# Attention pipeline of the two-layer conditioned block: score banks for the first and last trips, the bank of the first feed-forward transpose, and the order of Vector and GpSimd work

A Trainium2 kernel in raw Bass, reviewed for correctness before it was run.

## The reference

~~~python
import numpy as np
import jax
import jax.numpy as jnp
def _softmax(x, axis=-1):
    return jax.nn.softmax(x, axis=axis)
def _gelu(x):
    return jax.nn.gelu(x, approximate=True)
def _silu(x):
    return jax.nn.silu(x)
def _sigmoid(x):
    return jax.nn.sigmoid(x)
def _layernorm(x, axis=-1, eps=1e-05):
    m = jnp.mean(x, axis=axis, keepdims=True)
    v = jnp.var(x, axis=axis, keepdims=True)
    return (x - m) / jnp.sqrt(v + eps)
def _scatter_add(tgt, idx, src, axis=0):
    return tgt.at[idx].add(src)
def _segment_sum(src, seg, n):
    return jax.ops.segment_sum(src, seg, n)
kernel_name = 'mk_cond_seq_d2_seqx_r4_4ecc62'
def setup_inputs(seed: int=0):
    np.random.seed(seed)
    _w = jnp.asarray
    def _rec_inputs():
        import jax
        import jax.numpy as jnp
        _rk = jax.random.key(seed)
        x = -0.000125 + 0.9999 * jax.random.normal(jax.random.fold_in(_rk, 1), (16, 256, 256), jnp.float32)
        _lenS = 256 - jax.random.randint(jax.random.fold_in(_rk, 7), (16,), 0, max(1, 256 // 4) + 1, jnp.int32)
        _lenS2 = 256 - jax.random.randint(jax.random.fold_in(_rk, 8), (16,), 0, max(1, 256 // 4) + 1, jnp.int32)
        cond_1024 = 0.00782532 + 1.00527 * jax.random.normal(jax.random.fold_in(_rk, 11), (16, 256), jnp.float32)
        _validS = jnp.arange(256)[None, :] < _lenS[:, None]
        _validS2 = jnp.arange(256)[None, :] < _lenS2[:, None]
        _causal = jnp.tril(jnp.ones((256, 256), dtype=bool))
        mask_BxS_bf1 = jnp.ones((16, 256), dtype=bool)
        return (x, cond_1024, mask_BxS_bf1)
    x, cond_1024, mask_BxS_bf1 = _rec_inputs()
    def _L0_cond_setup():
        import jax, jax.numpy as jnp
        import numpy as np
        EPS_RMS = 1e-06
        EPS_Q = 1e-05
        def _weight_quant(w):
            scale = 1.0 / jnp.clip(jnp.mean(jnp.abs(w)), EPS_Q)
            wq = jnp.clip(jnp.round(w * scale), -1.0, 1.0) / scale
            return w + jax.lax.stop_gradient(wq - w)
        def _activation_quant(x):
            scale = 127.0 / jnp.clip(jnp.max(jnp.abs(x), axis=-1, keepdims=True), EPS_Q)
            xq = jnp.clip(jnp.round(x * scale), -128.0, 127.0) / scale
            return x + jax.lax.stop_gradient(xq - x)
        def _rmsnorm(x, weight):
            inv = jax.lax.rsqrt(jnp.mean(x * x, axis=-1, keepdims=True) + EPS_RMS)
            return x * inv * weight
        key = jax.random.key(seed)
        k1, k2, k3 = jax.random.split(key, 3)
        B, S, D, CD = (8, 1024, 256, 256)
        x = jax.random.normal(k1, (B, S, D), dtype=jnp.float32)
        c = jax.random.normal(k2, (B, CD), dtype=jnp.float32)
        w_proj = jax.random.normal(k3, (2 * D, CD), dtype=jnp.float32) * 0.02
        b_proj = jnp.zeros((2 * D,), dtype=jnp.float32)
        rms_weight = jnp.ones((D,), dtype=jnp.float32)
        return {'x': x, 'c': c, 'w_proj': w_proj, 'b_proj': b_proj, 'rms_weight': rms_weight}
    _L0_cond_all = _L0_cond_setup()
    _L0_cond_in = {k: v for k, v in _L0_cond_all.items() if k in ('w_proj', 'b_proj', 'rms_weight')}
    del _L0_cond_all
    def _L1_cond_setup():
        import jax, jax.numpy as jnp
        import numpy as np
        B, S, H, NH = (2, 512, 256, 16)
        HD = H // NH
        ROT = HD // 2
        COND, FF = (256, 4 * H)
        BASE = 10000.0
        EPS = 1e-05
        def _layer_norm(x, g, b):
            mu = jnp.mean(x, axis=-1, keepdims=True)
            var = jnp.mean(jnp.square(x - mu), axis=-1, keepdims=True)
            return (x - mu) * jax.lax.rsqrt(var + EPS) * g + b
        def _ada_norm(x, cond, g, b, w, bw):
            shift, scale = jnp.split(cond @ w + bw, 2, axis=-1)
            return _layer_norm(x, g, b) * (1.0 + scale[:, None, :]) + shift[:, None, :]
        def _rotary_sin_cos(seq_len):
            inv_freq = 1.0 / BASE ** (jnp.arange(ROT, dtype=jnp.float32) / ROT)
            freqs = jnp.arange(seq_len, dtype=jnp.float32)[:, None] * inv_freq[None, :]
            return (jnp.sin(freqs), jnp.cos(freqs))
        def _apply_rotary(x, sin, cos):
            xe, xo = (x[..., ::2], x[..., 1::2])
            re = xe * cos - xo * sin
            ro = xo * cos + xe * sin
            return jnp.stack((re, ro), axis=-1).reshape(x.shape)
        def _split_heads(x):
            b, s, _ = x.shape
            return x.reshape(b, s, NH, HD).transpose(0, 2, 1, 3)
        key = jax.random.key(seed)
        ks = jax.random.split(key, 16)
        w = lambda k, shape: jax.random.normal(k, shape, dtype=jnp.float32) * 0.02
        z = lambda shape: jnp.zeros(shape, dtype=jnp.float32)
        o = lambda shape: jnp.ones(shape, dtype=jnp.float32)
        return {'x': jax.random.normal(ks[0], (B, S, H), dtype=jnp.float32), 'cond': jax.random.normal(ks[1], (B, COND), dtype=jnp.float32), 'attn_mask': jnp.ones((B, S), dtype=bool), 'wq': w(ks[2], (H, H)), 'bq': z((H,)), 'wk': w(ks[3], (H, H)), 'bk': z((H,)), 'wv': w(ks[4], (H, H)), 'bv': z((H,)), 'wo': w(ks[5], (H, H)), 'bo': z((H,)), 'ln1_g': o((H,)), 'ln1_b': z((H,)), 'ada1_w': w(ks[6], (COND, 2 * H)), 'ada1_b': z((2 * H,)), 'ln2_g': o((H,)), 'ln2_b': z((H,)), 'ada2_w': w(ks[7], (COND, 2 * H)), 'ada2_b': z((2 * H,)), 'ff_w1': w(ks[8], (H, FF)), 'ff_b1': z((FF,)), 'ff_w2': w(ks[9], (FF, H)), 'ff_b2': z((H,))}
    _L1_cond_all = _L1_cond_setup()
    _L1_cond_in = {k: v for k, v in _L1_cond_all.items() if k in ('wq', 'bq', 'wk', 'bk', 'wv', 'bv', 'wo', 'bo', 'ln1_g', 'ln1_b', 'ada1_w', 'ada1_b', 'ln2_g', 'ln2_b', 'ada2_w', 'ada2_b', 'ff_w1', 'ff_b1', 'ff_w2', 'ff_b2')}
    del _L1_cond_all
    return {'x': x, 'cond_1024': cond_1024, 'mask_BxS_bf1': mask_BxS_bf1, 'L0_cond_w_proj': _L0_cond_in['w_proj'], 'L0_cond_b_proj': _L0_cond_in['b_proj'], 'L0_cond_rms_weight': _L0_cond_in['rms_weight'], 'L1_cond_wq': _L1_cond_in['wq'], 'L1_cond_bq': _L1_cond_in['bq'], 'L1_cond_wk': _L1_cond_in['wk'], 'L1_cond_bk': _L1_cond_in['bk'], 'L1_cond_wv': _L1_cond_in['wv'], 'L1_cond_bv': _L1_cond_in['bv'], 'L1_cond_wo': _L1_cond_in['wo'], 'L1_cond_bo': _L1_cond_in['bo'], 'L1_cond_ln1_g': _L1_cond_in['ln1_g'], 'L1_cond_ln1_b': _L1_cond_in['ln1_b'], 'L1_cond_ada1_w': _L1_cond_in['ada1_w'], 'L1_cond_ada1_b': _L1_cond_in['ada1_b'], 'L1_cond_ln2_g': _L1_cond_in['ln2_g'], 'L1_cond_ln2_b': _L1_cond_in['ln2_b'], 'L1_cond_ada2_w': _L1_cond_in['ada2_w'], 'L1_cond_ada2_b': _L1_cond_in['ada2_b'], 'L1_cond_ff_w1': _L1_cond_in['ff_w1'], 'L1_cond_ff_b1': _L1_cond_in['ff_b1'], 'L1_cond_ff_w2': _L1_cond_in['ff_w2'], 'L1_cond_ff_b2': _L1_cond_in['ff_b2']}
def reference(x, cond_1024, mask_BxS_bf1, L0_cond_w_proj, L0_cond_b_proj, L0_cond_rms_weight, L1_cond_wq, L1_cond_bq, L1_cond_wk, L1_cond_bk, L1_cond_wv, L1_cond_bv, L1_cond_wo, L1_cond_bo, L1_cond_ln1_g, L1_cond_ln1_b, L1_cond_ada1_w, L1_cond_ada1_b, L1_cond_ln2_g, L1_cond_ln2_b, L1_cond_ada2_w, L1_cond_ada2_b, L1_cond_ff_w1, L1_cond_ff_b1, L1_cond_ff_w2, L1_cond_ff_b2):
    import jax
    import jax.numpy as jnp
    def _L0_cond_ref(x, c, w_proj, b_proj, rms_weight):
        import jax, jax.numpy as jnp
        import numpy as np
        EPS_RMS = 1e-06
        EPS_Q = 1e-05
        def _weight_quant(w):
            scale = 1.0 / jnp.clip(jnp.mean(jnp.abs(w)), EPS_Q)
            wq = jnp.clip(jnp.round(w * scale), -1.0, 1.0) / scale
            return w + jax.lax.stop_gradient(wq - w)
        def _activation_quant(x):
            scale = 127.0 / jnp.clip(jnp.max(jnp.abs(x), axis=-1, keepdims=True), EPS_Q)
            xq = jnp.clip(jnp.round(x * scale), -128.0, 127.0) / scale
            return x + jax.lax.stop_gradient(xq - x)
        def _rmsnorm(x, weight):
            inv = jax.lax.rsqrt(jnp.mean(x * x, axis=-1, keepdims=True) + EPS_RMS)
            return x * inv * weight
        if c.ndim == 2:
            c = c[:, None, :]
        cq = _activation_quant(c)
        wq = _weight_quant(w_proj)
        emb = jnp.einsum('btc,dc->btd', cq, wq) + b_proj
        scale, shift = jnp.split(emb, 2, axis=-1)
        xn = _rmsnorm(x, rms_weight)
        return xn * (1.0 + scale) + shift
    def _L1_cond_ref(x, cond, attn_mask, wq, bq, wk, bk, wv, bv, wo, bo, ln1_g, ln1_b, ada1_w, ada1_b, ln2_g, ln2_b, ada2_w, ada2_b, ff_w1, ff_b1, ff_w2, ff_b2):
        import jax, jax.numpy as jnp
        import numpy as np
        B, S, H, NH = (2, 512, 256, 16)
        HD = H // NH
        ROT = HD // 2
        COND, FF = (256, 4 * H)
        BASE = 10000.0
        EPS = 1e-05
        def _layer_norm(x, g, b):
            mu = jnp.mean(x, axis=-1, keepdims=True)
            var = jnp.mean(jnp.square(x - mu), axis=-1, keepdims=True)
            return (x - mu) * jax.lax.rsqrt(var + EPS) * g + b
        def _ada_norm(x, cond, g, b, w, bw):
            shift, scale = jnp.split(cond @ w + bw, 2, axis=-1)
            return _layer_norm(x, g, b) * (1.0 + scale[:, None, :]) + shift[:, None, :]
        def _rotary_sin_cos(seq_len):
            inv_freq = 1.0 / BASE ** (jnp.arange(ROT, dtype=jnp.float32) / ROT)
            freqs = jnp.arange(seq_len, dtype=jnp.float32)[:, None] * inv_freq[None, :]
            return (jnp.sin(freqs), jnp.cos(freqs))
        def _apply_rotary(x, sin, cos):
            xe, xo = (x[..., ::2], x[..., 1::2])
            re = xe * cos - xo * sin
            ro = xo * cos + xe * sin
            return jnp.stack((re, ro), axis=-1).reshape(x.shape)
        def _split_heads(x):
            b, s, _ = x.shape
            return x.reshape(b, s, NH, HD).transpose(0, 2, 1, 3)
        residual = x
        h = _ada_norm(x, cond, ln1_g, ln1_b, ada1_w, ada1_b)
        q = _split_heads(h @ wq + bq)
        k = _split_heads(h @ wk + bk)
        v = _split_heads(h @ wv + bv)
        sin, cos = _rotary_sin_cos(x.shape[1])
        q = _apply_rotary(q, sin, cos)
        k = _apply_rotary(k, sin, cos)
        scores = jnp.einsum('bhqd,bhkd->bhqk', q, k) / np.sqrt(HD).astype(np.float32)
        scores = jnp.where(attn_mask[:, None, None, :], scores, -jnp.inf)
        attn = jax.nn.softmax(scores, axis=-1)
        out = jnp.einsum('bhqk,bhkd->bhqd', attn, v)
        out = out.transpose(0, 2, 1, 3).reshape(x.shape[0], x.shape[1], H)
        x = residual + out @ wo + bo
        residual = x
        h = _ada_norm(x, cond, ln2_g, ln2_b, ada2_w, ada2_b)
        ff = jax.nn.gelu(h @ ff_w1 + ff_b1, approximate=False) @ ff_w2 + ff_b2
        return residual + ff
    x = _L0_cond_ref(x, cond_1024, L0_cond_w_proj, L0_cond_b_proj, L0_cond_rms_weight)
    x = _L1_cond_ref(x, cond_1024, mask_BxS_bf1, L1_cond_wq, L1_cond_bq, L1_cond_wk, L1_cond_bk, L1_cond_wv, L1_cond_bv, L1_cond_wo, L1_cond_bo, L1_cond_ln1_g, L1_cond_ln1_b, L1_cond_ada1_w, L1_cond_ada1_b, L1_cond_ln2_g, L1_cond_ln2_b, L1_cond_ada2_w, L1_cond_ada2_b, L1_cond_ff_w1, L1_cond_ff_b1, L1_cond_ff_w2, L1_cond_ff_b2)
    return x
_drawn_inputs = setup_inputs
def setup_inputs(seed=0):
    import zlib
    import numpy as np
    out = dict(_drawn_inputs(seed))
    spreads = {'L0_cond_b_proj': (0.0, 0.1),
     'L0_cond_rms_weight': (1.0, 0.2),
     'L1_cond_bq': (0.0, 0.8),
     'L1_cond_bk': (0.0, 0.8),
     'L1_cond_bv': (0.0, 0.273),
     'L1_cond_bo': (0.0, 0.1),
     'L1_cond_ln1_g': (1.0, 0.6),
     'L1_cond_ln1_b': (0.0, 0.771),
     'L1_cond_ada1_b': (0.0, 0.8),
     'L1_cond_ln2_g': (1.0, 0.6),
     'L1_cond_ln2_b': (0.0, 0.73),
     'L1_cond_ada2_b': (0.0, 0.555),
     'L1_cond_ff_b1': (0.0, 0.1),
     'L1_cond_ff_b2': (0.0, 0.1)}
    factors = {'L1_cond_wq': 8.0, 'L1_cond_wk': 8.0}
    for name, (base, spread) in spreads.items():
        noise = np.random.default_rng([zlib.crc32(name.encode()), seed]).standard_normal(out[name].shape)
        drawn = base * np.exp(spread * noise) if base else spread * noise
        out[name] = jnp.asarray(drawn.astype(out[name].dtype))
    for name, factor in factors.items():
        out[name] = (out[name] * factor).astype(out[name].dtype)
    return out
~~~

## The kernel before

This version passed the check below.

Parts that the change does not touch are left out, as marked.

~~~python
from contextlib import ExitStack
import numpy as np
import concourse.bass as bass
from concourse import mybir
F32 = mybir.dt.float32
F32R = mybir.dt.float32r
U8 = mybir.dt.uint8
ACT = mybir.ActivationFunctionType
ALU = mybir.AluOpType
AX = mybir.AxisListType
P = 128
NB, SEQ, D = 16, 256, 256
NH, HD = 16, 16
FF = 1024
NT = SEQ // P
KD = D // P
MF = FF // P
PAIRS = NH // 2
QUADS = NH // 4
STK = 64
VW = 32
EPS_RMS, EPS_LN, EPS_Q = 1e-6, 1e-5, 1e-5
ROUND = 1.5 * 2.0 ** 23
MASKED = 1e30
V_G, V_B, V_ADA, V_BV, V_F1, V_SPLIT, V_SEL = 0, 4, 8, 16, 18, 26, 27
V_ONE = V_SEL + NB
V_N = V_ONE + 1
R_QK, R_O, R_F, R_N = 0, 2 * D, 3 * D, 4 * D
SETUP_COND = 10
SETUP_WSUM = SETUP_COND + 1
SETUP_WQ = SETUP_WSUM + 2 * KD + 7
SETUP_EMB = SETUP_WQ + 4
SETUP_AFF = SETUP_EMB + 4
SETUP_ALL = SETUP_AFF + 5
PE_CT, PE_SUM, PE_EMB, PE_ADA, PE_BIAS = 1, 2, 3, 4, 5
def build(nc, x_in, cond, cond_t, mask, wproj_t, rows48, vecs, bias_row, rope, ident_in,
          wqkv_in, wo_in, ada1_in, ada2_in, w1_in, w2_in, out):
    with ExitStack() as ctx:
        def sb(name, shape, dt=F32):
            return ctx.enter_context(nc.sbuf_tensor(name, shape, dt))
        def pb(name, shape):
            return ctx.enter_context(nc.psum_tensor(name, shape, F32))
        def sem(name):
            return ctx.enter_context(nc.semaphore(name))
        X = sb("X", [P, NB * NT, D])
# ... lines 46 to 139 left out
        bn2_s, mv2_ready, rstd2_s, rstd2_ready, xh2_ready = (sem(n) for n in ("bn2_s", "mv2_ready", "rstd2_s", "rstd2_ready", "xh2_ready"))
        xt2_done, h2_f, h2_hi, h2T_ready, f1_done = (sem(n) for n in ("xt2_done", "h2_f", "h2_hi", "h2T_ready", "f1_done"))
        gelued, g_hi, g_ready, f2_done, y_ready = (sem(n) for n in ("gelued", "g_hi", "g_ready", "f2_done", "y_ready"))
        stored = [sem("stored0"), sem("stored1")]
        def ff_bank(m):
            return (s1, s2)[m // 4][:, m // 2 % 2, m % 2, :]
        def wait(eng, s, value):
            if not isinstance(value, int) or value > 0:
                eng.wait_ge(s, value)
        def pipeline(eng, iteration):
# ... lines 150 to 156 left out
        def live(b):
            return not isinstance(b, int) or 0 <= b < NB
        def first(b):
            return isinstance(b, int) and b == -3
        def last(b):
            return isinstance(b, int) and b == NB - 1
        def feed_forward(eng, iteration):
            for n in range(1, 4):
# ... lines 165 to 170 left out
        block = ctx.enter_context(nc.Block())
        def by(s, per, n):
            return lambda batch: (s, batch * per + n)
        USES = [(0, 1, by(stk_ready[1], 4, 1)), (1, 1, by(stk_ready[1], 4, 2)),
                (2, 1, by(stk_ready[1], 4, 3)), (0, 1, by(stk_ready[1], 4, 4)),
                (1, 0, by(mrow_ready, 2, 2)), (2, 3, by(x1_ready, 1, 1)),
                (0, 2, by(rotated, 2, 1)), (1, -1, by(on_ready, 2, 1)),
                (2, 2, by(rotated, 2, 2)), (0, -1, by(on_ready, 2, 2)),
                (1, 1, by(mrow_ready, 2, 1)),
                (2, 1, by(v_ready, 1, 1)), (0, -1, by(on_f, 1, 1)),
                (1, 2, by(stk_ready[0], 4, 1)), (2, 2, by(stk_ready[0], 4, 2)),
                (0, 2, by(stk_ready[0], 4, 3)), (1, 2, by(stk_ready[0], 4, 4)),
                (2, -1, by(x2_ready, 1, 1)), (1, 3, by(h_f, 1, 1))]
        (U_STK1, U_MT1, U_AB, U_QK, U_BT, U_V, U_ONT, U_MT0, U_STK0, U_WO, U_XT) = (
            (0, 1, 2, 3), 4, 5, (6, 8), (7, 9), 11, 12, 10, (13, 14, 15, 16), 17, 18)
        x2_bank0 = s1[:, 0].rearrange("p t n -> p (t n)")
        def bank(k):
            return mb[USES[k][0]]
        def bank_free(eng, b, k):
            m = USES[k][0]
            while True:
                b, k = (b, k - 1) if k else (b - 1, len(USES) - 1)
                if isinstance(b, int) and b < -3:
                    return
                if USES[k][0] == m and live(b + USES[k][1]):
                    break
            s, value = USES[k][2](b + USES[k][1])
            wait(eng, s, value)
        @block.sync
        def _(sp):
            sp.dma_start(c16, cond).then_inc(ld["c16"], 16)
            sp.dma_start(wp, wproj_t.rearrange("(k p) n -> p k n", p=P)).then_inc(ld["wp"], 16)
            sp.dma_start(ident[:], ident_in).then_inc(ld["ident"], 16)
            sp.dma_start(condT[:], cond_t.rearrange("(k p) n -> p k n", p=P)).then_inc(ld["ada"], 16)
            for n, a in enumerate((ada1_in, ada2_in)):
# ... lines 206 to 213 left out
            def load_x(b, par):
                sp.dma_start(X[:, bass.ds(b * NT, NT), :],
                             x_in[bass.ds(b * SEQ, SEQ), :].rearrange("(t p) n -> p t n", p=P)).then_inc(x_loaded[par], 16)
            load_x(0, 0)
            sp.dma_start(wqkv_raw, wqkv_in.rearrange("(k p) n -> p k n", p=P)).then_inc(ld["wqkv"], 16)
# ... lines 219 to 225 left out
            def maxima_to_stacks(par, u):
                for j in range(2):
                    sp.dma_start(qst[STK * j:STK * j + 1, par, 4 * u:4 * u + 4, :].bitcast(F32),
                                 mrow[32 * u + 4 * j:32 * u + 4 * j + 4, :].bitcast(F32)).then_inc(max_in[u], 16)
            def iteration(b, par, hb):
# ... lines 231 to 249 left out
        def _(pool):
# ... lines 251 to 268 left out
            def iteration(b, par, hb):
# ... lines 270 to 277 left out
                if live(l):
                    wait(pool, ab_done, l)
                    g.tensor_copy(sel_b[:], vec[0:48, bass.ds(l + V_SEL, 1)].to_broadcast([48, P])).then_inc(sel_ready, 1)
                if first(b):
                    inverse_rms()
# ... lines 283 to 285 left out
                def add_bo():
                    if live(f):
                        if isinstance(f, int) and f == 0:
                            pool.wait_ge(bias_ready, 1)
                        wait(pool, xh_ready, f + 1)
                        x1 = X[:, bass.ds(f * NT, NT), :]
                        g.tensor_tensor(x1, x1, bias_sb[:, 0:1, :].to_broadcast([P, NT, D]), ALU.add).then_inc(bo_added, 1)
                early = isinstance(b, int) and b < 0
                if not early:
                    add_bo()
# ... lines 296 to 302 left out
                if live(s):
                    wait(pool, pv_done, 4 * b)
                    for t in range(NT):
                        m = g.tensor_copy(val[:, 1 - par, t, :, HD:HD + 1],
                                          mask_f[:, bass.ds(s, 1), t:t + 1].to_broadcast([P, NH, 1]))
                    m.then_inc(vmask_ready, 1)
                add(0)
                add(1)
                if first(b):
                    for n, (w, raw) in enumerate(((wqkv[:], wqkv_raw), (wo[:], wo_raw), (w2[:], w2_raw))):
                        pool.wait_ge(act_setup, n + 1)
                        g.tensor_tensor(w[:, 1], raw, w[:, 0].bitcast(F32), ALU.subtract).then_inc(pool_setup, 1)
                def lower(t):
                    if live(f):
                        wait(pool, hi_ready, 2 * f + t + 1)
                        slots = tok[:, t].rearrange("p a h (s e) -> p a h s e", e=HD)
                        src = qk[:, t, :].rearrange("p (a h e) -> p a h e", a=2, e=HD)
                        g.tensor_tensor(slots[:, 0, :, 3, :], src[:, 0], slots[:, 0, :, 1, :].bitcast(F32), ALU.subtract)
                        g.tensor_tensor(slots[:, 1, :, 2, :], src[:, 1], slots[:, 1, :, 1, :].bitcast(F32), ALU.subtract)
                        g.tensor_copy(slots[:, 1, :, 0, 1:2],
                                      mask_b[:, bass.ds(f, 1), t:t + 1].to_broadcast([P, NH, 1])).then_inc(tok_ready, 1)
                lower(0)
                if live(l):
                    wait(pool, mv_ready, l + 1)
                    g.tensor_tensor(var2[:], mv[:, :, 1], eps_ln[:], ALU.add).then_inc(rstd_s, 1)
                    wait(pool, rstd_s, l + 1)
                    wait(pool, xh_ready, l)
                    g.tensor_tensor(rstd[:], var2[:], neg_half[:], ALU.pow).then_inc(rstd_ready, 1)
                lower(1)
                if early:
                    add_bo()
                if last(b):
                    rstd2(0)
                    pool.wait_ge(act_setup, 4)
                    g.tensor_tensor(w1[:, 1], w1_raw[:], w1[:, 0].bitcast(F32), ALU.subtract).then_inc(pool_setup, 1)
                    h2_lower(0, 0)
                on_lower(b - 1)
                if last(b):
                    rstd2(1)
            pool.wait_ge(ld["small"], 16 * 6)
            def rstd2(n):
                if live(n):
                    wait(pool, mv2_ready, n + 1)
                    g.tensor_tensor(var2[:], mv[:, :, 1], eps_ln[:], ALU.add).then_inc(rstd2_s, 1)
                    wait(pool, rstd2_s, n + 1)
                    wait(pool, xh2_ready, n)
# ... lines 349 to 358 left out
            def add_b2(n):
                if live(n):
                    wait(pool, xh2_ready, n + 1)
                    x2 = X[:, bass.ds(n * NT, NT), :]
                    g.tensor_tensor(x2, x2, bias_sb[:, 1:2, :].to_broadcast([P, NT, D]), ALU.add).then_inc(b2_added, 1)
            def ff_iteration(n, par, hn):
# ... lines 365 to 373 left out
            g_lower(0, 0, 0)
            g_lower(0, 0, 1)
            on_lower(NB - 1)
            g_lower(0, 0, 2)
            g_lower(0, 0, 3)
            add_b2(0)
            feed_forward(pool, ff_iteration)
        @block.scalar
        def _(act):
            def exp(b, p):
                if live(b):
                    wait(act, s2_done, 8 * b + p + 1)
                    if p % 2 == 0:
                        wait(act, pv_done, 4 * b + p // 2 - 1)
                    nc.scalar.activation(prob[:, (p // 2) % 2, 2 * (p % 2):2 * (p % 2) + 2].rearrange("p j t n -> p (j t n)"),
                                         s2[:].rearrange("p j t n -> p (j t n)"), ACT.Exp,
                                         scale=1.0 / float(np.sqrt(HD))).then_inc(exped, 1)
            def mix_out(b, par, g):
                if live(b):
                    wait(act, pv_done, 4 * b + g + 1)
                    if g == 0:
                        wait(act, bt_done, 2 * (b - 1))
                    nc.scalar.copy(oT[:, par, g, :], po[:, 0:SEQ]).then_inc(ot_ready, 1)
            def stack(n, par, u, w):
                if live(n):
                    t, keys = w // 2, w % 2
                    src = bank((U_STK0, U_STK1)[u][w])[:].rearrange("p (i n) -> p i n", i=4)
                    wait(act, tq_done[u], 4 * n + w + 1)
                    wait(act, s2_done, 8 * (n - 2) + 4 * (u + 1))
                    nc.scalar.copy((qst, kst)[keys][:, par, 4 * u:4 * u + 4, t * P:(t + 1) * P], src).then_inc(stk_ready[u], 1)
            def hi(f, t):
                if live(f):
# ... lines 406 to 420 left out
            def affine2(n, src):
                if live(n):
                    wait(act, xt2_done, n + 1)
                    wait(act, h2T_ready, n)
                    for k in range(KD):
                        a = nc.scalar.activation(hf[:, k, :], src[:, k * SEQ:(k + 1) * SEQ], ACT.Identity,
                                                 bias=aff[:, 1, KD + k, bass.ds(n, 1)], scale=aff[:, 0, KD + k, bass.ds(n, 1)])
                    a.then_inc(h2_f, 1)
            def gelu(n, i):
                if live(n):
# ... lines 431 to 509 left out
        def _(dve):
# ... lines 511 to 533 left out
            for k in range(KD):
                for o in (0, 32):
                    step(v.tensor_copy(cqT[:, k, o:o + NB], mb[0][:, k * NB:(k + 1) * NB]))
            dve.wait_ge(pe_setup, PE_SUM)
            step(v.tensor_scalar(w_st[:, 1:2], mb[1][:, 0:1], 1.0 / (2 * D * D), EPS_Q, ALU.mult, ALU.max))
            step(v.reciprocal(w_st[:, 2:3], w_st[:, 1:2]))
            step(v.tensor_scalar(wpq, wp, w_st[:, 2:3], ROUND, ALU.mult, ALU.add))
            step(v.tensor_scalar(wpq, wpq, ROUND, 1.0, ALU.subtract, ALU.min))
            step(v.tensor_scalar(wpq, wpq, -1.0, w_st[:, 1:2], ALU.max, ALU.mult))
            step(v.tensor_tensor(wpq, wpq, wp, ALU.subtract))
            step(v.tensor_tensor(wpq, wpq, wp, ALU.add))
            assert count[0] == SETUP_WQ
            dve.wait_ge(ld["small"], 16 * 6)
            dve.wait_ge(pe_setup, PE_EMB)
            step(v.tensor_tensor(emb, mb[2][0:48, :], r16[:, 0:2 * D], ALU.add))
            step(v.scalar_tensor_tensor(out=emb[:, 0:D], in0=emb[:, 0:D], scalar=1.0, in1=r16[:, 2 * D:3 * D],
                                        op0=ALU.add, op1=ALU.mult))
# ... lines 551 to 555 left out
            def column(c, n):
                return vec[:, c:c + n].rearrange("p (m o) -> p m o", o=1).to_broadcast([P, n, NB])
            step(v.tensor_tensor(aff_s[:].rearrange("p s m b -> p (s m) b"), po[:, 0:8 * NB].rearrange("p (m b) -> p m b", b=NB),
                                 column(V_ADA, 8), ALU.add))
# ... lines 560 to 565 left out
                step(v.scalar_tensor_tensor(out=brow_r[:], in0=brow_h.bitcast(F32), scalar=vec[:, V_SPLIT:V_SPLIT + 1], in1=brow,
                                            op0=ALU.mult, op1=ALU.add))
                dve.wait_ge(zeroed, 11)
                step(v.tensor_copy(ones_r[:], vec[:, V_ONE:V_ONE + 1].to_broadcast([P, P])))
                step(v.tensor_copy(mask_f[:], mask_u8[:]))
                step(v.tensor_scalar(mask_b[:], mask_f[:], -1.0, MASKED, ALU.add, ALU.mult))
                assert count[0] == SETUP_ALL
                dve.wait_ge(pool_setup, 3)
            def maxima(s, p):
                if live(s):
                    u, i = p // 4, p % 4
                    wait(dve, s1_done, 8 * s + p + 1)
                    if i == 0:
                        wait(dve, mt_done, 2 * (s - 1) + u + 1)
                    dst = nmax[:, u].rearrange("p t (j i) -> p j t i", i=4)
                    v.tensor_reduce(dst[:, 8 * u:8 * u + 2, :, i:i + 1], s1[:], AX.X, ALU.max, negate=True).then_inc(maxed, 1)
            def maxima_row(n, u):
                if live(n):
                    wait(dve, mt_done, 2 * n + u + 1)
                    wait(dve, max_in[u], 32 * n)
                    v.tensor_copy(mrow[32 * u:32 * u + 8, :], bank((U_MT0, U_MT1)[u])[32 * u:32 * u + 8, 0:SEQ]).then_inc(mrow_ready, 1)
            def rotate(f, t):
                if live(f):
                    src = bank(U_QK[t])[:].rearrange("p (h e) -> p h e", e=HD)
                    swap = bank(U_QK[t])[:].rearrange("p (h i two) -> p h i two", i=HD // 2, two=2)[:, :, :, ::-1]
                    wait(dve, qk_done, 2 * f + t + 1)
                    wait(dve, summed, 2 * (f - 1) + t + 1)
                    v.tensor_tensor(rot[:, t, 0, :].rearrange("p (h e) -> p h e", e=HD), src,
                                    rope_sb[:, 0, t:t + 1, :].to_broadcast([P, 2 * NH, HD]), ALU.mult)
                    v.tensor_tensor(rot[:, t, 1, :].rearrange("p (h i two) -> p h i two", i=HD // 2, two=2), swap,
                                    rope_sb[:, 1, t:t + 1, :].rearrange("p o (i two) -> p o i two", two=2)
# ... lines 597 to 607 left out
            def on_upper(n):
                if live(n):
                    wait(dve, on_f, n + 1)
                    wait(dve, wo_done, n)
                    v.tensor_copy(onT[:, 0], onf[:]).then_inc(on_hi, 1)
            def residual(n):
                if live(n):
                    wait(dve, wo_done, n + 1)
                    wait(dve, bo_added, n + 1)
                    x2 = X[:, bass.ds(n * NT, NT), :]
                    v.tensor_tensor(x2, bank(U_WO)[:].rearrange("p (t n) -> p t n", t=NT), x2, ALU.add).then_inc(x2_ready, 1)
            def iteration(b, par, hb):
                f, s, l = b + 2, b + 1, b + 3
                if live(f):
                    wait(dve, h_f, f + 1)
                    wait(dve, v_done, f - 1)
                    v.tensor_copy(hT[:, par, 0], hf[:]).then_inc(h_hi, 1)
                maxima(s, 0)
                if last(b):
                    norm2(0)
                maxima(s, 1)
                residual(b - 2)
                maxima_row(b, 1)
                maxima(s, 2)
                ab = bank(U_AB)[:].rearrange("p (ab o n) -> p ab o n", ab=2, o=1)
                if live(l):
                    wait(dve, rin_ready, l + 1)
                    wait(dve, ab_done, l + 1)
                    for t in range(NT):
                        x1 = X[:, bass.ds(l * NT + t, 1), :]
                        a = v.scalar_tensor_tensor(out=x1, in0=x1, scalar=rin[:, t:t + 1], in1=ab[:, 0],
                                                   op0=ALU.mult, op1=ALU.mult)
                    a.then_inc(scaled, 1)
                    wait(dve, scaled, l + 1)
                    x1 = X[:, bass.ds(l * NT, NT), :]
                    v.tensor_tensor(x1, x1, ab[:, 1].to_broadcast([P, NT, D]), ALU.add).then_inc(x1_ready, 1)
                if isinstance(f, int) and f == 0:
                    dve.wait_ge(pe_setup, PE_BIAS)
                    v.tensor_copy(bias_sb[:].rearrange("p a n -> p (a n)"),
                                  s1[:, 0].rearrange("p t n -> p (t n)")).then_inc(bias_ready, 1)
                rotate(f, 0)
                maxima(s, 3)
                normalise(b - 1, 0)
                if last(b):
                    h2_upper(0, 0)
                rotate(f, 1)
                if live(l):
                    wait(dve, x1_ready, l + 1)
                    v.tensor_copy(wait_pad[:], ident[:, 0:1])
                    for t in range(NT):
                        a = v.bn_stats(bn[:, t, :], X[:, bass.ds(l * NT + t, 1), :].rearrange("p o n -> p (o n)"))
                    a.then_inc(bn_s, 1)
                    wait(dve, bn_s, l + 1)
                    v.tensor_copy(wait_pad[:], ident[:, 0:1])
                    for t in range(NT):
                        a = v.bn_aggr(mv[:, t, :], bn[:, t, :])
                    a.then_inc(mv_ready, 1)
                maxima(s, 4)
                normalise(b - 1, 1)
                maxima_row(s, 0)
                if live(s):
                    wait(dve, v_done, s + 1)
                    wait(dve, pv_done, 4 * b)
                    for t in range(NT):
                        a = v.tensor_scalar(val[:, 1 - par, t, :, 0:HD],
                                            bank(U_V)[:, t * D:(t + 1) * D].rearrange("p (h e) -> p h e", e=HD),
                                            mask_f[:, bass.ds(s, 1), t], None, ALU.mult)
                    a.then_inc(v_ready, 1)
                maxima(s, 5)
                on_upper(b - 1)
                if last(b):
                    norm2(1)
                maxima(s, 6)
                if live(l):
                    wait(dve, rstd_ready, l + 1)
                    wait(dve, xt_done, l)
                    for t in range(NT):
                        a = v.tensor_scalar(xh[:, t, :], X[:, bass.ds(l * NT + t, 1), :].rearrange("p o n -> p (o n)"),
                                            mv[:, t, 0:1], rstd[:, t:t + 1], ALU.subtract, ALU.mult)
                    a.then_inc(xh_ready, 1)
                if first(b):
                    setup_rest()
                maxima(s, 7)
            def h2_upper(n, par):
                if live(n):
                    wait(dve, h2_f, n + 1)
                    wait(dve, f1_done, 4 * (n - 1))
                    v.tensor_copy(hT[:, par, 0], hf[:]).then_inc(h2_hi, 1)
            def norm2(n):
                if live(n):
                    for t in range(NT):
                        a = v.bn_stats(bn[:, t, :], X[:, bass.ds(n * NT + t, 1), :].rearrange("p o n -> p (o n)"))
                    a.then_inc(bn2_s, 1)
                    wait(dve, bn2_s, n + 1)
                    v.tensor_copy(wait_pad[:], ident[:, 0:1])
                    for t in range(NT):
                        a = v.bn_aggr(mv[:, t, :], bn[:, t, :])
                    a.then_inc(mv2_ready, 1)
                    wait(dve, rstd2_ready, n + 1)
                    wait(dve, xt2_done, n)
                    for t in range(NT):
                        a = v.tensor_scalar(xh[:, t, :], X[:, bass.ds(n * NT + t, 1), :].rearrange("p o n -> p (o n)"),
                                            mv[:, t, 0:1], rstd[:, t:t + 1], ALU.subtract, ALU.mult)
                    a.then_inc(xh2_ready, 1)
            def g_upper(n, par, i):
# ... lines 713 to 717 left out
            def ff_iteration(n, par, hn):
                norm2(n + 1)
                if isinstance(n, int) and n == 1:
                    residual(NB - 1)
                g_upper(n, par, 0)
                g_upper(n, par, 1)
# ... lines 724 to 726 left out
                if live(n - 1):
# ... lines 728 to 730 left out
                    v.tensor_tensor(yout[:, 1 - par], mb[2 * (1 - par)][:].rearrange("p (t n) -> p t n", t=NT),
                                    X[:, bass.ds((n - 1) * NT, NT), :], ALU.add).then_inc(y_ready, 1)
            pipeline(dve, iteration)
            h2_upper(1, 1)
            residual(NB - 2)
            normalise(NB - 1, 0)
            normalise(NB - 1, 1)
# ... lines 738 to 746 left out
        def _(pe):
            def mm(o, lhs, rhs, start=True, stop=True):
                return nc.tensor.matmul(o, lhs, rhs, start=start, stop=stop, skip_group_check=True)
            def mm3(o, lhs, rhs, start=True, stop=True):
                mm(o, lhs[0], rhs[0], start, False)
                mm(o, lhs[0], rhs[1], False, False)
                return mm(o, lhs[1], rhs[0], False, stop)
            pe.wait_ge(ld["ident"], 16)
            pe.wait_ge(dve_setup, SETUP_COND)
            for k in range(KD):
                a = nc.tensor.transpose(mb[0][:, k * NB:(k + 1) * NB], cq16[:, k * P:(k + 1) * P], ident[0:NB, 0:NB])
            a.then_inc(pe_setup, 1)
            pe.wait_ge(zeroed, 3)
            pe.wait_ge(dve_setup, SETUP_WSUM)
            mm(mb[1][:, 0:1], all_ones[:], w_st[:, 0:1]).then_inc(pe_setup, 1)
            pe.wait_ge(ld["ada"], 48)
            for n in range(2):
                if n == 1:
                    pe.wait_ge(dve_setup, SETUP_WQ)
                    for k in range(KD):
                        a = mm(mb[2][0:48, :], cqT[:, k, :], wpq[:, k, :], k == 0, k == KD - 1)
                    a.then_inc(pe_setup, 1)
                for m in range(4):
                    c = (m // KD * 2 + n) * KD + m % KD
                    for k in range(KD):
                        a = mm(po[:, c * NB:(c + 1) * NB], ada_sb[n][:, k, m * P:(m + 1) * P],
                               condT[:, k, :], k == 0, k == KD - 1)
            a.then_inc(pe_setup, 1)
            pe.wait_ge(dve_setup, SETUP_EMB)
            def scores(b, par, p):
                if live(b):
                    if p % 4 == 0:
                        wait(pe, max_in[p // 4], 32 * (b + 1))
                    wait(pe, exped, 8 * b + p)
                    for t in range(NT):
                        for j in range(2):
                            r = slice(STK * j, STK * (j + 1))
                            a = mm(s2[:, j, t, :], kst[r, par, p, t * P:(t + 1) * P], qst[r, par, p, :])
                    a.then_inc(s2_done, 1)
            def scores_for_max(s, par, p):
                if live(s):
                    if isinstance(s, int) and s == 0 and p == 0:
                        pe.wait_ge(bias_ready, 1)
                    if p % 4 == 0:
                        wait(pe, stk_ready[p // 4], 4 * (s + 1))
                    wait(pe, maxed, 8 * s + p)
                    for t in range(NT):
                        for j in range(2):
                            r = slice(STK * j, STK * (j + 1))
                            a = mm(s1[:, j, t, :], qst[r, par, p, t * P:(t + 1) * P], kst[r, par, p, :])
                    a.then_inc(s1_done, 1)
            def mix(b, par, g):
                if live(b):
                    wait(pe, exped, 8 * b + 2 * g + 2)
                    if g == 0:
                        wait(pe, v_ready, b + 1)
                        wait(pe, vmask_ready, b + 1)
                    wait(pe, ot_ready, 4 * b + g)
                    for t in range(NT):
                        for j in range(4):
                            a = mm(po[VW * j:VW * (j + 1), 0:SEQ], val[:, par, t, 4 * g + j, :], prob[:, g % 2, j, t, :],
                                   t == 0, t == NT - 1)
                    a.then_inc(pv_done, 1)
            def stack(b, n, u, w):
                if live(n):
                    t, keys, k = w // 2, w % 2, (U_STK0, U_STK1)[u][w]
                    if u == 0 and keys == 0:
                        wait(pe, tok_ready, 2 * n + t + 1)
                    bank_free(pe, b, k)
                    src = tok[:, t, keys].rearrange("p (i j) s -> p i (j s)", j=2).bitcast(F32)
                    for i in range(4):
                        a = nc.tensor.transpose(bank(k)[:, i * P:(i + 1) * P], src[:, 4 * u + i, :], ident[:])
                    a.then_inc(tq_done[u], 1)
            def maxima_t(b, n, u):
                if live(n):
                    k = (U_MT0, U_MT1)[u]
                    wait(pe, maxed, 8 * n + 4 * (u + 1))
                    bank_free(pe, b, k)
                    for t in range(NT):
                        a = nc.tensor.transpose(bank(k)[:, t * P:(t + 1) * P], nmax[:, u, t, :], ident[:])
                    a.then_inc(mt_done, 1)
            def project_qk(b, f, par, t):
                if live(f):
                    if isinstance(f, int) and f == 0 and t == 0:
                        pe.wait_ge(dve_setup, SETUP_ALL)
                        mm(s1[:, 0].rearrange("p t n -> p (t n)"), ones_r[:], brow_r[:, R_O:R_N]).then_inc(pe_setup, 1)
                        pe.wait_ge(pool_setup, 2)
                    if t == 0:
                        wait(pe, hT_ready, f + 1)
                    bank_free(pe, b, U_QK[t])
                    for k in range(KD):
                        mm3(bank(U_QK[t])[:], [hT[:, par, a, k, t * P:(t + 1) * P] for a in (0, 1)],
                            [wqkv[:, a, k, 0:2 * D] for a in (0, 1)], k == 0, False)
                    mm(bank(U_QK[t])[:], ones_r[:], brow_r[:, R_QK:R_QK + 2 * D], False, True).then_inc(qk_done, 1)
            def project_v(b, s, par):
                if live(s):
# ... lines 843 to 848 left out
            def mix_back(b, n, par, t):
                if live(n):
                    wait(pe, ot_ready, 4 * n + 4)
                    bank_free(pe, b, U_BT[t])
                    for g in range(QUADS):
                        a = nc.tensor.transpose(bank(U_BT[t])[:, g * P:(g + 1) * P], oT[:, par, g, t * P:(t + 1) * P], ident[:])
                    a.then_inc(bt_done, 1)
            def mix_t(b, n):
                if live(n):
                    wait(pe, on_ready, 2 * n + 2)
                    bank_free(pe, b, U_ONT)
                    for k in range(KD):
                        for t in range(NT):
                            a = nc.tensor.transpose(bank(U_ONT)[:, k * SEQ + t * P:k * SEQ + (t + 1) * P],
                                                    on[:, t, k * P:(k + 1) * P], ident[:])
                    a.then_inc(ont_done, 1)
            def project_out(b, n):
# ... lines 866 to 874 left out
            def rows_ab(b, l):
                if live(l):
                    wait(pe, sel_ready, l + 1)
                    bank_free(pe, b, U_AB)
                    mm(bank(U_AB)[:], sel_b[:], emb_r[:]).then_inc(ab_done, 1)
            def x_t(b, l):
                if live(l):
                    wait(pe, xh_ready, l + 1)
                    bank_free(pe, b, U_XT)
                    for k in range(KD):
                        for t in range(NT):
                            a = nc.tensor.transpose(bank(U_XT)[:, k * SEQ + t * P:k * SEQ + (t + 1) * P],
                                                    xh[:, t, k * P:(k + 1) * P], ident[:])
                    a.then_inc(xt_done, 1)
            def iteration(b, par, hb):
                f, s, l, odd = b + 2, b + 1, b + 3, 1 - par
                def attend(p):
                    scores(b, par, p)
                    scores_for_max(s, odd, p)
                    if p == 0:
                        mix(b - 1, odd, 3)
                    elif p % 2 == 0:
                        mix(b, par, p // 2 - 1)
                    if last(b) and p >= 5 and p < 7:
                        pe.wait_ge(pool_setup, 4)
                        ff1(0, 0, p - 5)
                attend(0)
                stack(b, s, 1, 0)
                stack(b, s, 1, 1)
                attend(1)
                stack(b, s, 1, 2)
                stack(b, s, 1, 3)
                maxima_t(b, b, 1)
                if last(b):
                    x2_t(0, x2_bank0)
                attend(2)
                rows_ab(b, l)
                project_qk(b, f, par, 0)
                mix_back(b, b - 1, odd, 0)
                attend(3)
                project_qk(b, f, par, 1)
                mix_back(b, b - 1, odd, 1)
                attend(4)
                maxima_t(b, s, 0)
                project_v(b, s, odd)
                attend(5)
                mix_t(b, b - 1)
                stack(b, f, 0, 0)
                stack(b, f, 0, 1)
                attend(6)
                stack(b, f, 0, 2)
                stack(b, f, 0, 3)
                attend(7)
                project_out(b, b - 1)
                x_t(b, l)
                if last(b):
                    x2_t(1, mb[1])
            def x2_t(n, dst):
                if live(n):
                    wait(pe, xh2_ready, n + 1)
                    wait(pe, h2_f, n)
                    for k in range(KD):
                        for t in range(NT):
                            a = nc.tensor.transpose(dst[:, k * SEQ + t * P:k * SEQ + (t + 1) * P],
                                                    xh[:, t, k * P:(k + 1) * P], ident[:])
                    a.then_inc(xt2_done, 1)
            def ff1(n, par, i):
                if live(n):
                    if i == 0:
# ... lines 944 to 950 left out
            def ff2(n, par, t, half):
                if live(n):
                    if t == 0:
                        wait(pe, g_ready, 4 * n + 2 * half + 2)
                        if half == 0:
                            wait(pe, y_ready, n - 1)
                    o = mb[2 * par][:, t * D:(t + 1) * D]
                    for m in range(4 * half, 4 * half + 4):
                        a = mm3(o, [g[:, par, m, t * P:(t + 1) * P] for g in (g_h, g_l)], [w2[:, a, m, :] for a in (0, 1)],
                                m == 0, m == MF - 1)
                    if half and t:
                        a.then_inc(f2_done, 1)
            def ff_iteration(n, par, hn):
                for i in range(4):
                    ff1(n, par, i)
                    if isinstance(n, int) and n == 1:
                        if i == 0:
                            pe.wait_ge(on_f, NB)
# ... lines 969 to 977 left out
            ff1(0, 0, 2)
            pe.wait_ge(h2_f, 2)
            mix_back(NB, NB - 1, 1, 0)
            mix_back(NB, NB - 1, 1, 1)
# ... lines 982 to 984 left out
def kernel(**inputs):
# ... lines 986 to 1027 left out
    for name, v in ins.items():
        arrays[f"in_{name}"] = v = np.ascontiguousarray(v)
        args.append(nc.dram_tensor(f"in_{name}", v.shape, mybir.dt.from_np(v.dtype), kind="ExternalInput").ap())
    args.append(nc.dram_tensor("out_0", (NB * SEQ, D), F32, kind="ExternalOutput").ap())
# ... lines 1032 to 1035 left out
~~~

## The change

The change shortens the filling and draining trips of the batch pipeline. When one of the two score stages is idle (batch 0's maxima, batch 15's scores), the other alternates between `s1` and `s2`, so the matmuls of a pair need not wait for the reader of the pair before. The transpose for the first feed-forward batch moves from `s1` to `mb[2]` so that `s1` is free for this. The residual addition, the LayerNorm statistics and `lower(1)` also change places so that the TensorEngine gets its banks and tokens sooner.

~~~diff
--- before.py
+++ after.py
@@ -182,9 +182,13 @@
                 (0, 2, by(stk_ready[0], 4, 3)), (1, 2, by(stk_ready[0], 4, 4)),
                 (2, -1, by(x2_ready, 1, 1)), (1, 3, by(h_f, 1, 1))]
         (U_STK1, U_MT1, U_AB, U_QK, U_BT, U_V, U_ONT, U_MT0, U_STK0, U_WO, U_XT) = (
             (0, 1, 2, 3), 4, 5, (6, 8), (7, 9), 11, 12, 10, (13, 14, 15, 16), 17, 18)
-        x2_bank0 = s1[:, 0].rearrange("p t n -> p (t n)")
+        x2_bank0 = mb[2]
+        def max_banks(s, p):
+            return s2 if isinstance(s, int) and s == 0 and p in (1, 3, 5) else s1
+        def score_banks(b, p):
+            return s1 if last(b) and p in (1, 3) else s2
         def bank(k):
             return mb[USES[k][0]]
         def bank_free(eng, b, k):
             m = USES[k][0]
@@ -321,15 +325,15 @@
                         g.tensor_tensor(slots[:, 1, :, 2, :], src[:, 1], slots[:, 1, :, 1, :].bitcast(F32), ALU.subtract)
                         g.tensor_copy(slots[:, 1, :, 0, 1:2],
                                       mask_b[:, bass.ds(f, 1), t:t + 1].to_broadcast([P, NH, 1])).then_inc(tok_ready, 1)
                 lower(0)
+                lower(1)
                 if live(l):
                     wait(pool, mv_ready, l + 1)
                     g.tensor_tensor(var2[:], mv[:, :, 1], eps_ln[:], ALU.add).then_inc(rstd_s, 1)
                     wait(pool, rstd_s, l + 1)
                     wait(pool, xh_ready, l)
                     g.tensor_tensor(rstd[:], var2[:], neg_half[:], ALU.pow).then_inc(rstd_ready, 1)
-                lower(1)
                 if early:
                     add_bo()
                 if last(b):
                     rstd2(0)
@@ -385,9 +389,9 @@
                     wait(act, s2_done, 8 * b + p + 1)
                     if p % 2 == 0:
                         wait(act, pv_done, 4 * b + p // 2 - 1)
                     nc.scalar.activation(prob[:, (p // 2) % 2, 2 * (p % 2):2 * (p % 2) + 2].rearrange("p j t n -> p (j t n)"),
-                                         s2[:].rearrange("p j t n -> p (j t n)"), ACT.Exp,
+                                         score_banks(b, p)[:].rearrange("p j t n -> p (j t n)"), ACT.Exp,
                                          scale=1.0 / float(np.sqrt(HD))).then_inc(exped, 1)
             def mix_out(b, par, g):
                 if live(b):
                     wait(act, pv_done, 4 * b + g + 1)
@@ -577,9 +581,9 @@
                     wait(dve, s1_done, 8 * s + p + 1)
                     if i == 0:
                         wait(dve, mt_done, 2 * (s - 1) + u + 1)
                     dst = nmax[:, u].rearrange("p t (j i) -> p j t i", i=4)
-                    v.tensor_reduce(dst[:, 8 * u:8 * u + 2, :, i:i + 1], s1[:], AX.X, ALU.max, negate=True).then_inc(maxed, 1)
+                    v.tensor_reduce(dst[:, 8 * u:8 * u + 2, :, i:i + 1], max_banks(s, p)[:], AX.X, ALU.max, negate=True).then_inc(maxed, 1)
             def maxima_row(n, u):
                 if live(n):
                     wait(dve, mt_done, 2 * n + u + 1)
                     wait(dve, max_in[u], 32 * n)
@@ -624,10 +628,10 @@
                     v.tensor_copy(hT[:, par, 0], hf[:]).then_inc(h_hi, 1)
                 maxima(s, 0)
                 if last(b):
                     norm2(0)
+                residual(b - 2)
                 maxima(s, 1)
-                residual(b - 2)
                 maxima_row(b, 1)
                 maxima(s, 2)
                 ab = bank(U_AB)[:].rearrange("p (ab o n) -> p ab o n", ab=2, o=1)
                 if live(l):
@@ -650,19 +654,8 @@
                 normalise(b - 1, 0)
                 if last(b):
                     h2_upper(0, 0)
                 rotate(f, 1)
-                if live(l):
-                    wait(dve, x1_ready, l + 1)
-                    v.tensor_copy(wait_pad[:], ident[:, 0:1])
-                    for t in range(NT):
-                        a = v.bn_stats(bn[:, t, :], X[:, bass.ds(l * NT + t, 1), :].rearrange("p o n -> p (o n)"))
-                    a.then_inc(bn_s, 1)
-                    wait(dve, bn_s, l + 1)
-                    v.tensor_copy(wait_pad[:], ident[:, 0:1])
-                    for t in range(NT):
-                        a = v.bn_aggr(mv[:, t, :], bn[:, t, :])
-                    a.then_inc(mv_ready, 1)
                 maxima(s, 4)
                 normalise(b - 1, 1)
                 maxima_row(s, 0)
                 if live(s):
@@ -673,8 +666,19 @@
                                             bank(U_V)[:, t * D:(t + 1) * D].rearrange("p (h e) -> p h e", e=HD),
                                             mask_f[:, bass.ds(s, 1), t], None, ALU.mult)
                     a.then_inc(v_ready, 1)
                 maxima(s, 5)
+                if live(l):
+                    wait(dve, x1_ready, l + 1)
+                    v.tensor_copy(wait_pad[:], ident[:, 0:1])
+                    for t in range(NT):
+                        a = v.bn_stats(bn[:, t, :], X[:, bass.ds(l * NT + t, 1), :].rearrange("p o n -> p (o n)"))
+                    a.then_inc(bn_s, 1)
+                    wait(dve, bn_s, l + 1)
+                    v.tensor_copy(wait_pad[:], ident[:, 0:1])
+                    for t in range(NT):
+                        a = v.bn_aggr(mv[:, t, :], bn[:, t, :])
+                    a.then_inc(mv_ready, 1)
                 on_upper(b - 1)
                 if last(b):
                     norm2(1)
                 maxima(s, 6)
@@ -776,25 +780,30 @@
             def scores(b, par, p):
                 if live(b):
                     if p % 4 == 0:
                         wait(pe, max_in[p // 4], 32 * (b + 1))
-                    wait(pe, exped, 8 * b + p)
+                    if last(b):
+                        pe.wait_ge(*((maxed, 8 * NB) if p == 1 else (exped, 8 * b + (0, 0, 1, 2, 3, 5, 6, 7)[p])))
+                    else:
+                        wait(pe, exped, 8 * b + p)
+                    dst = score_banks(b, p)
                     for t in range(NT):
                         for j in range(2):
                             r = slice(STK * j, STK * (j + 1))
-                            a = mm(s2[:, j, t, :], kst[r, par, p, t * P:(t + 1) * P], qst[r, par, p, :])
+                            a = mm(dst[:, j, t, :], kst[r, par, p, t * P:(t + 1) * P], qst[r, par, p, :])
                     a.then_inc(s2_done, 1)
             def scores_for_max(s, par, p):
                 if live(s):
                     if isinstance(s, int) and s == 0 and p == 0:
                         pe.wait_ge(bias_ready, 1)
                     if p % 4 == 0:
                         wait(pe, stk_ready[p // 4], 4 * (s + 1))
-                    wait(pe, maxed, 8 * s + p)
+                    wait(pe, maxed, (0, 0, 1, 2, 3, 4, 5, 7)[p] if isinstance(s, int) and s == 0 else 8 * s + p)
+                    dst = max_banks(s, p)
                     for t in range(NT):
                         for j in range(2):
                             r = slice(STK * j, STK * (j + 1))
-                            a = mm(s1[:, j, t, :], qst[r, par, p, t * P:(t + 1) * P], kst[r, par, p, :])
+                            a = mm(dst[:, j, t, :], qst[r, par, p, t * P:(t + 1) * P], kst[r, par, p, :])
                     a.then_inc(s1_done, 1)
             def mix(b, par, g):
                 if live(b):
                     wait(pe, exped, 8 * b + 2 * g + 2)
@@ -896,8 +905,9 @@
                     elif p % 2 == 0:
                         mix(b, par, p // 2 - 1)
                     if last(b) and p >= 5 and p < 7:
                         pe.wait_ge(pool_setup, 4)
+                        pe.wait_ge(exped, 8 * b + 4)
                         ff1(0, 0, p - 5)
                 attend(0)
                 stack(b, s, 1, 0)
                 stack(b, s, 1, 1)
@@ -924,8 +934,10 @@
                 attend(6)
                 stack(b, f, 0, 2)
                 stack(b, f, 0, 3)
                 attend(7)
+                if last(b):
+                    pe.wait_ge(h2_f, 1)
                 project_out(b, b - 1)
                 x_t(b, l)
                 if last(b):
                     x2_t(1, mb[1])
~~~

## The check

The check is the build for the chip, then a run in the instruction-level simulator with its race detector on. The run must end, and the outputs must be finite and agree with the reference within bounds. The ways it can end:

A. it passes
B. a data race: two accesses to the same memory (SBUF, PSUM or DRAM) that nothing orders, a PSUM bank conflict among them
C. a semaphore race: a wait that different increments can meet, or an increment or clear that is not ordered with a wait and can change what the wait sees
D. deadlock or hang: instructions wait on each other for ever, whether the build finds the cycle, the simulator stops, or the run times out
E. NaN or inf turns up in an output or on the way
F. wrong values: finite, but they differ from the reference by more than the check allows
G. a read of memory that was never written or still holds another tile's data, or an access out of bounds
H. the build refuses the kernel: no space, an operand or instruction that the hardware rules do not allow, or a check of the builder such as low-precision accumulation
I. the chip stops the program with an error

## The review, before the run

**`x2_bank0 = mb[2]` (least trusted).** In trip b=15 the TensorEngine calls `x2_t(0, x2_bank0)` before `attend(2)`. The old target `s1` was idle there. `mb[2]` is one of the rotating banks listed in `USES`, and `x2_t` does not call `bank_free`. Its only waits are `wait(pe, xh2_ready, n + 1)`, here 1, and `wait(pe, h2_f, n)`, here 0, which emits nothing.

The previous user of `mb[2]` is entry 17 (`U_WO`): `project_out(14, 13)` at the end of trip 14. Its reader is `residual(13)`, which the Vector engine runs in trip 15 as `residual(b - 2)` and which signals `x2_ready` = 14. The Vector order in that trip is `norm2(0)`, then `residual(13)`. `norm2(0)` raises `xh2_ready` to 1 before `residual(13)` starts. The diff moves `residual` ahead of `maxima(s, 1)`, but it still follows `norm2(0)`.

Everything else the TensorEngine waits on in trip 15 before `x2_t` was searched for another edge:
- `max_in[0]` ≥ 512, `exped` ≥ 120 and `ot_ready` ≥ 59 do not follow `residual(13)`.
- `maxed` ≥ 128 comes from `maxima(15, 7)` in Vector trip 14.
- `bank_free` in `maxima_t(15, 15, 1)` gives `mrow_ready` ≥ 31, also from trip 14.
- `x2_ready` ≥ 14 is first asked for by `bank_free` in `project_out(15, 14)`, at the end of the trip.

So the transposes into `mb[2]` and the Vector read of the same bank by `residual(13)` are unordered. Timing makes overlap likely: the TensorEngine tends to be parked on `xh2_ready`, and that increment releases it just as the Vector engine goes on to `residual(13)`. The Trainium skill's PSUM page calls such an access by two engines to one bank and quadrant a collision. Batch 13's projection could also be overwritten before it is read.

**Later use of `mb[2]`.** `affine2(0)` reads it. The new `pe.wait_ge(h2_f, 1)` before `project_out(15, 14)` protects that read. Safe.

**`max_banks`, batch 0.** Banks by p are s1,s2,s1,s2,s1,s2,s1,s1. The `maxed` waits 0,0,1,2,3,4,5,7 each cover the previous reader of the same bank. `scores(0, 0)` next writes `s2`; the TensorEngine has already waited for `maxed` ≥ 7, which covers `maxima(0, 5)`. The bias row in `s1` is still guarded by `bias_ready`. Safe.

**`score_banks`, batch 15.** Pairs 1 and 3 use `s1`. Pair 1 waits for `maxed` = 128, the last maxima read of `s1`. Pair 2 waits for 121, pair 3 for 122, pair 4 for 123 and pair 5 for 125. Pairs 6 and 7 wait for 126 and 127. Each is the exp that empties the bank. `ff1(0, 0, 0)` waits for `exped` ≥ 124, the exp of pair 3. ScalarE selects the same banks through `score_banks`. Safe.

**Vector order.** `residual(b - 2)` needs `wo_done` from the end of the previous TensorEngine trip and an old `bo_added`, so it can run ahead of `maxima(s, 1)`. The statistics now follow `maxima(s, 5)`. `rstd_ready` is needed only after `maxima(s, 6)`, and `x_t` comes at the end of the trip. `bn` is reused only after `rstd_ready`, which also follows GpSimd's read of `mv`. No cycle found.

**GpSimd order.** `lower(1)` waits for `hi_ready` = 2f+2, which follows `rotate(f, 1)`. That no longer sits behind the statistics, and nothing on the visible path to it needs `rstd_ready`. ScalarE's exact order is not shown, so a small deadlock risk remains.

**Counts, shapes and numerics.** Increments per trip are unchanged, with eight each on `maxed`, `exped`, `s1_done` and `s2_done`. `s1` and `s2` are used with the same shape, and `mb[2]` offers the 512 columns that `x2_t` needs. Arithmetic is unchanged.

Chances: A 4%, B 89%, C 1%, D 2%, E 0.5%, F 2%, G 0.5%, H 0.5%, I 0.5%.

Forecast: B

## The result

The version failed with a data race.

~~~text
PsumBankConflict: PSUM bank conflict (core 0): PE WRITE(mb2) and the earlier DVE READ(mb2) both use PSUM bank 7, partitions 0-31, and nothing orders them: the earlier instruction is DVE instruction #574 and engine PE is only synchronized with DVE instructions through #573. Two engines may not access one 2048-byte PSUM bank within the same 32-partition quadrant at the same time, reads included and whether or not their bytes overlap (here partitions 0-127 on DVE and 0-127 on PE): the bank is one single-ported RAM per partition and the hardware does not arbitrate. On trn2 the NEFF runs to completion and NRT reports TRAINIUM_NC_ERROR_TYPE_PSUM_COLLISION (NRT_EXEC_COMPLETED_WITH_ERR, code 1004), a colliding read can return corrupted data and a colliding Activation or DVE write is mostly dropped; measured for every pairing of a PE write, an Activation read or write and a DVE read or write in one block, clean across quadrants and across banks. Order the two with a semaphore wait, or put them on different banks. (neuron-cc's scheduler fences such pairs, in a pass concourse does not run; Tile serializes the accesses to each PSUM bank.)
Prior Instruction I-2632 : DVE TensorTensor wait:S[bo_added]>=14 out=[dt.float32@X_set+6656:[[8192, 128], [1, 512]]] in=[dt.float32@mb2_set:[[512, 128], [1, 512]], dt.float32@X_set+6656:[[8192, 128], [1, 512]]] op=AluOpType.add  update:S[x2_ready]++1
Current Instruction I-4981 :  PE Matmult wait:S[xh2_ready]>=1 out=[dt.float32@mb2_set:[[512, 128], [1, 128]]] in=[dt.float32@ident_set:[[128, 128], [1, 128]], dt.float32@xh_set:[[512, 128], [1, 128]]] start_tensor_calc=True stop_tensor_calc=True is_transpose=True tile_size=(128, 128) tile_position=(0, 0) 
~~~

## The repair

A later version passed the same check. Against the failing version:

~~~diff
--- before.py
+++ after.py
@@ -910,18 +910,19 @@
                         ff1(0, 0, p - 5)
                 attend(0)
                 stack(b, s, 1, 0)
                 stack(b, s, 1, 1)
                 attend(1)
                 stack(b, s, 1, 2)
                 stack(b, s, 1, 3)
                 maxima_t(b, b, 1)
                 if last(b):
+                    pe.wait_ge(x2_ready, NB - 2)
                     x2_t(0, x2_bank0)
                 attend(2)
                 rows_ab(b, l)
                 project_qk(b, f, par, 0)
                 mix_back(b, b - 1, odd, 0)
                 attend(3)
                 project_qk(b, f, par, 1)
                 mix_back(b, b - 1, odd, 1)
                 attend(4)
~~~

## Why

**The fault.** The change sets `x2_bank0 = mb[2]`. The old target, `s1[:, 0]`, was free at that point of the last trip. No maxima run there for batch 16, and the TensorEngine has already waited for `maxed` ≥ 128 in `maxima_t(15, 15, 1)`. The change gives `s1` to score pairs 1 and 3 of batch 15, so the transpose moves to a bank of the rotation.

In the rotation, every user of `mb[2]` whose body is printed calls `bank_free`, which waits for the previous user's reader; the bodies of `project_v` and `project_out` are left out. `x2_t` does not call it. Its waits are `wait(pe, xh2_ready, n + 1)` and `wait(pe, h2_f, n)`; for n = 0 the first asks for 1 and the second emits nothing.

**The order of events.**
1. The last live user of `mb[2]` before trip 15 is entry 17 of `USES` in trip 14, `project_out(14, 13)`. Entries 2, 5, 8, 11 and 14 are dead in trip 15, because their offsets point past batch 15.
2. That bank's reader is `residual(13)`, which runs in Vector trip 15 through `residual(b - 2)`.
3. In that trip `maxima(16, 0)` emits nothing, so the Vector engine runs `norm2(0)` and then `residual(13)`. The last operation of `norm2(0)` raises `xh2_ready` to 1.
4. On the TensorEngine, `x2_t(0, x2_bank0)` comes before `attend(2)` and starts once `xh2_ready` is 1. Nothing it has waited for follows `residual(13)`. The direct wait for it, `x2_ready` ≥ 14, which `bank_free` computes for `project_out(15, 14)` (body not printed), stands at the end of the trip. Waits that cover it indirectly, such as `mrow_ready` ≥ 32 in the first `mix_back` of the trip, also come after `x2_t`.

The message agrees with this. The Vector operand at `X_set+6656` is batch 13, since 13 × NT × D = 13 × 512 = 6656. Its wait `S[bo_added]>=14` is n + 1 for n = 13, and its update is `S[x2_ready]++1`. The TensorEngine instruction is a transpose into `mb2_set` that waits for `S[xh2_ready]>=1`. The engine is ordered after #573 and the read is #574. By the code, #573 is the closing `tensor_scalar` of `norm2(0)`, one instruction before the read.

There are two hazards in one. The engines may use the bank at the same moment. The transposes also fill all 512 columns, so they could replace batch 13's output projection before it is added to X.

**The repair.** The only line added is `pe.wait_ge(x2_ready, NB - 2)` before `x2_t(0, x2_bank0)`. `residual` raises `x2_ready` once per batch in order, so 14 means that `residual(13)` has finished. This is the value `bank_free` computes for entry 17 of trip 14. It is a real ordering edge that removes both hazards, and it does not merely silence the check.

It adds no cycle. `residual(13)` needs `wo_done` from `project_out(14, 13)`, which is earlier in TensorEngine order, and `norm2(0)`, whose `xh2_ready` the TensorEngine needed anyway.

The rest of the change stands untouched in the version that passed: the alternating score banks, the moved statistics, `lower(1)`, the added `exped` and `h2_f` waits. None of it caused this failure. Moving `residual(b - 2)` above `maxima(s, 1)` does not matter here either: in trip 15 that maximum emits nothing, so `residual(13)` follows `norm2(0)` in both orders.

Running `residual(13)` before `norm2(0)` would also make `xh2_ready` imply the read (not run).

**Not settled.** The failing run does not show whether its outputs would have been wrong, or how far apart the two accesses were.

## On a chip

Yes, whenever the two accesses overlap: the Trainium skill's PSUM page reports that a TensorE write and a VectorE read on one bank and quadrant raise `PSUM_COLLISION` and mostly give the reader wrong data, and the tool message says that a colliding read can return corrupted data. By the code, a late `residual(13)` would also read transposed values instead of batch 13's projection, without any collision. How often the timing would allow either is not shown.

## The review in hindsight

The review was right, in both letter and place. The deciding step was to find the previous user of `mb[2]` and its reader, and then to place that reader against the semaphore the new writer waits for: "`norm2(0)` raises `xh2_ready` to 1 before `residual(13)` starts."

It then closed the escape routes by listing the TensorEngine's other waits in trip 15 with values (`exped` ≥ 120, `maxed` ≥ 128, `mrow_ready` ≥ 31). It also found that `x2_ready` ≥ 14 comes only at the end of the trip. That missing wait is the one the repair adds.

It saw that the new `h2_f` wait protects the later use of `mb[2]` but not the earlier one. Its verdicts of safe on the score banks and its finding of no cycle in the moved Vector work are borne out by the later version, which kept them and passed. The small deadlock risk it left open on the GpSimd order did not show in that run.

## What to carry to other kernels

When a write is moved to another PSUM bank, find the last live user of the new bank, its reader, and the semaphore that reader raises, and check that the writer waits for that value. A wait for the writer's own input does not by itself free its output bank, even when both come from the same engine: an increment does not cover instructions that follow the one that carries it. Banks guarded by a helper such as `bank_free` need an equivalent ordering in any code that writes them without the helper. Check both ends of the borrowed period, the reader before it as well as the user after it.
